# A change to a kernel

A Trainium2 kernel in raw Bass. Each change is traced through the code before it is run; then its result is given, and at the end why.

## The reference

~~~python
import numpy as np
import jax
import jax.numpy as jnp
def _softmax(x, axis=-1):
    return jax.nn.softmax(x, axis=axis)
def _gelu(x):
    return jax.nn.gelu(x, approximate=True)
def _silu(x):
    return jax.nn.silu(x)
def _sigmoid(x):
    return jax.nn.sigmoid(x)
def _layernorm(x, axis=-1, eps=1e-05):
    m = jnp.mean(x, axis=axis, keepdims=True)
    v = jnp.var(x, axis=axis, keepdims=True)
    return (x - m) / jnp.sqrt(v + eps)
def _scatter_add(tgt, idx, src, axis=0):
    return tgt.at[idx].add(src)
def _segment_sum(src, seg, n):
    return jax.ops.segment_sum(src, seg, n)
kernel_name = 'mk_adj_ffn_d1_adj_r2_3ab2ab'
def setup_inputs(seed: int=0):
    np.random.seed(seed)
    _w = jnp.asarray
    def _rec_inputs():
        import jax
        import jax.numpy as jnp
        _gk = jax.random.key(seed)
        x = -0.0002928 + 1 * jax.random.normal(jax.random.fold_in(_gk, 1), (1354, 256), jnp.float32)
        _a = jax.random.bernoulli(jax.random.fold_in(_gk, 2), 0.00295421, (1354, 1354))
        _a = jnp.logical_or(_a, jnp.swapaxes(_a, -1, -2))
        _a = jnp.logical_or(_a, jnp.eye(1354, dtype=bool))
        _af = _a.astype(jnp.float32)
        _af = _af * jax.random.uniform(jax.random.fold_in(_gk, 3), (1354, 1354), jnp.float32, 0.05, 1)
        adj = _af
        return (x, adj)
    x, adj = _rec_inputs()
    def _L0_gnn_setup():
        import jax, jax.numpy as jnp
        import numpy as np
        IN_F = 256
        OUT_F = 256
        N = 4096
        key = jax.random.key(seed)
        k1, k2, k3 = jax.random.split(key, 3)
        x = jax.random.normal(k1, (N, IN_F), dtype=jnp.float32)
        graph = jax.random.uniform(k2, (N, N), dtype=jnp.float32)
        std = float(np.sqrt(2.0 / (IN_F + OUT_F)))
        weight = jax.random.normal(k3, (IN_F, OUT_F), dtype=jnp.float32) * std
        bias = jnp.zeros((OUT_F,), dtype=jnp.float32)
        return {'x': x, 'graph': graph, 'weight': weight, 'bias': bias}
    _L0_gnn_all = _L0_gnn_setup()
    _L0_gnn_in = {k: v for k, v in _L0_gnn_all.items() if k in ('weight', 'bias')}
    del _L0_gnn_all
    def _L0_ffn_setup():
        import jax, jax.numpy as jnp
        import numpy as np
        B, S, D = (4, 1024, 256)
        E, H, K = (8, 512, 2)
        def _moe_forward(x, router_w, router_b, w1, b1, wg, bg, wv, bv, w2, b2):
            b, s, d = x.shape
            xf = x.reshape(-1, d)
            T = xf.shape[0]
            scores = xf @ router_w + router_b
            probs = jax.nn.softmax(scores, axis=-1)
            topk_p, topk_i = jax.lax.top_k(probs, K)
            gates = jnp.zeros((T, E), xf.dtype).at[jnp.arange(T)[:, None], topk_i].set(topk_p)
            h = jnp.einsum('td,edh->teh', xf, w1) + b1[None]
            gated = jax.nn.silu(jnp.einsum('teh,ehf->tef', h, wg) + bg[None]) * (jnp.einsum('teh,ehf->tef', h, wv) + bv[None])
            y = jnp.einsum('tef,efd->ted', gated, w2) + b2[None]
            out = jnp.einsum('ted,te->td', y, gates)
            return out.reshape(b, s, d)
        key = jax.random.key(seed)
        ks = jax.random.split(key, 8)
        s_in = 0.02
        return {'x': jax.random.normal(ks[0], (B, S, D), jnp.float32), 'router_w': jax.random.normal(ks[1], (D, E), jnp.float32) * s_in, 'router_b': jnp.zeros((E,), jnp.float32), 'w1': jax.random.normal(ks[2], (E, D, H), jnp.float32) * s_in, 'b1': jnp.zeros((E, H), jnp.float32), 'wg': jax.random.normal(ks[3], (E, H, H), jnp.float32) * s_in, 'bg': jnp.zeros((E, H), jnp.float32), 'wv': jax.random.normal(ks[4], (E, H, H), jnp.float32) * s_in, 'bv': jnp.zeros((E, H), jnp.float32), 'w2': jax.random.normal(ks[5], (E, H, D), jnp.float32) * s_in, 'b2': jnp.zeros((E, D), jnp.float32)}
    _L0_ffn_all = _L0_ffn_setup()
    _L0_ffn_in = {k: v for k, v in _L0_ffn_all.items() if k in ('router_w', 'router_b', 'w1', 'b1', 'wg', 'bg', 'wv', 'bv', 'w2', 'b2')}
    del _L0_ffn_all
    return {'x': x, 'adj': adj, 'L0_gnn_weight': _L0_gnn_in['weight'], 'L0_gnn_bias': _L0_gnn_in['bias'], 'L0_ffn_router_w': _L0_ffn_in['router_w'], 'L0_ffn_router_b': _L0_ffn_in['router_b'], 'L0_ffn_w1': _L0_ffn_in['w1'], 'L0_ffn_b1': _L0_ffn_in['b1'], 'L0_ffn_wg': _L0_ffn_in['wg'], 'L0_ffn_bg': _L0_ffn_in['bg'], 'L0_ffn_wv': _L0_ffn_in['wv'], 'L0_ffn_bv': _L0_ffn_in['bv'], 'L0_ffn_w2': _L0_ffn_in['w2'], 'L0_ffn_b2': _L0_ffn_in['b2']}
def reference(x, adj, L0_gnn_weight, L0_gnn_bias, L0_ffn_router_w, L0_ffn_router_b, L0_ffn_w1, L0_ffn_b1, L0_ffn_wg, L0_ffn_bg, L0_ffn_wv, L0_ffn_bv, L0_ffn_w2, L0_ffn_b2):
    import jax
    import jax.numpy as jnp
    def _L0_gnn_ref(x, graph, weight, bias):
        import jax, jax.numpy as jnp
        import numpy as np
        IN_F = 256
        OUT_F = 256
        N = 4096
        gt = graph.T
        deg = jnp.sum(gt, axis=1)
        d_inv_sqrt = deg ** (-0.5)
        norm = d_inv_sqrt[:, None] * gt * d_inv_sqrt[None, :]
        h = x @ weight
        y = norm @ h + bias
        return y
    def _L0_ffn_ref(x, router_w, router_b, w1, b1, wg, bg, wv, bv, w2, b2):
        import jax, jax.numpy as jnp
        import numpy as np
        B, S, D = (4, 1024, 256)
        E, H, K = (8, 512, 2)
        def _moe_forward(x, router_w, router_b, w1, b1, wg, bg, wv, bv, w2, b2):
            b, s, d = x.shape
            xf = x.reshape(-1, d)
            T = xf.shape[0]
            scores = xf @ router_w + router_b
            probs = jax.nn.softmax(scores, axis=-1)
            topk_p, topk_i = jax.lax.top_k(probs, K)
            gates = jnp.zeros((T, E), xf.dtype).at[jnp.arange(T)[:, None], topk_i].set(topk_p)
            h = jnp.einsum('td,edh->teh', xf, w1) + b1[None]
            gated = jax.nn.silu(jnp.einsum('teh,ehf->tef', h, wg) + bg[None]) * (jnp.einsum('teh,ehf->tef', h, wv) + bv[None])
            y = jnp.einsum('tef,efd->ted', gated, w2) + b2[None]
            out = jnp.einsum('ted,te->td', y, gates)
            return out.reshape(b, s, d)
        return _moe_forward(x, router_w, router_b, w1, b1, wg, bg, wv, bv, w2, b2)
    x = x + _L0_gnn_ref(_layernorm(x, axis=-1), adj, L0_gnn_weight, L0_gnn_bias)
    x = x + _L0_ffn_ref(_layernorm(x, axis=-1)[None], L0_ffn_router_w, L0_ffn_router_b, L0_ffn_w1, L0_ffn_b1, L0_ffn_wg, L0_ffn_bg, L0_ffn_wv, L0_ffn_bv, L0_ffn_w2, L0_ffn_b2)[0]
    return x
_drawn_inputs = setup_inputs
def setup_inputs(seed=0):
    import zlib
    import numpy as np
    out = dict(_drawn_inputs(seed))
    spreads = {'L0_gnn_bias': (0.0, 0.1),
     'L0_ffn_router_b': (0.0, 0.798),
     'L0_ffn_b1': (0.0, 0.8),
     'L0_ffn_bg': (0.0, 0.8),
     'L0_ffn_bv': (0.0, 0.8),
     'L0_ffn_b2': (0.0, 0.335)}
    factors = {'L0_ffn_router_w': 2.746,
     'L0_ffn_w1': 8.0,
     'L0_ffn_wg': 8.0,
     'L0_ffn_wv': 8.0,
     'L0_ffn_w2': 8.0}
    for name, (base, spread) in spreads.items():
        noise = np.random.default_rng([zlib.crc32(name.encode()), seed]).standard_normal(out[name].shape)
        drawn = base * np.exp(spread * noise) if base else spread * noise
        out[name] = jnp.asarray(drawn.astype(out[name].dtype))
    for name, factor in factors.items():
        out[name] = (out[name] * factor).astype(out[name].dtype)
    return out
~~~

## The kernel

This version passes the check below. Parts that the changes do not touch are left out, as marked.

~~~python
from contextlib import ExitStack
import concourse.bass as bass
from concourse import mybir
F32 = mybir.dt.float32
F16 = mybir.dt.float16
I32 = mybir.dt.int32
U32 = mybir.dt.uint32
ALU = mybir.AluOpType
ACT = mybir.ActivationFunctionType
AX = mybir.AxisListType.X
EPS = 1e-5
P = 128
S_ADJ = 1024.0
S_W = 64.0
S_X = 2.0
def gnn_moe(nc, x, adj, gnn_w, gnn_b, router_w, router_b, w1, b1, wg, bg, wv, bv, w2, b2, out, rows_dram):
    N, D = x.shape
    E, _, H = w1.shape
    NT = -(-N // P)
    KD, KH = D // P, H // P
    ROW = D + E
    MAXT = (2 * N + E * P) // P
    LIN = MAXT + NT + 3
    C_W1, C_WG, C_WV, C_W2 = 0, KD * H, KD * H + KH * H, KD * H + 2 * KH * H
    C_END = C_W2 + KH * D
    HALF = C_WV
    PIECE = 1024
    assert C_END == 2 * HALF and HALF % PIECE == 0
    PIECES = C_END // PIECE
    CONV0 = 1
    SH = S_X * S_W
    SV = SH * S_W
    H_SB = 4.0 * S_X * S_W
    D_SC = S_ADJ ** -0.5
    OUT_STORES = 16 * NT
    X_PARTS = [(0, 4), (4, N // P)]
    LN_PARTS = [(0, 4), (4, NT)]
    def rows(t):
        return min(P, N - t * P)
    ctx = ExitStack()
    with ctx:
        def sb(name, shape, dt=F32):
            return ctx.enter_context(nc.sbuf_tensor(name, shape, dt))
        def sem(name):
            return ctx.enter_context(nc.semaphore(name))
        bank = [ctx.enter_context(nc.psum_tensor(f"bank{i}", [P, 512], F32)) for i in range(8)]
        ident = sb("ident", [P, P])
        before = sb("before", [P, P], F16)
        ones = sb("ones", [P, P], F16)
        iota_p = sb("iota_p", [P, P], F16)
        iota_s = sb("iota_s", [P, E * NT], F16)
        iota_e = sb("iota_e", [P, 2, E])
        token1 = sb("token1", [P, NT])
# ... lines 54 to 58 left out
        x_sb = sb("x_sb", [P, NT, D])
# ... lines 60 to 73 left out
        mv = sb("mv", [P, NT, 2])
        var1 = sb("var1", [P, NT])
        rstd1 = sb("rstd1", [P, NT])
        xn1 = sb("xn1", [P, 2, D])
        xnT1 = sb("xnT1", [P, 2, KD, NT * P], F16)
        h_sb = sb("h_sb", [P, NT, D])
        h_hi = sb("h_hi", [P, NT, D], F16)
# ... lines 81 to 85 left out
        st2 = sb("st2", [P, 2, 6])
        mv2 = sb("mv2", [P, 2, 2])
        rstd2 = sb("rstd2", [P, 2])
        row = sb("row", [P, 4, ROW])
        xnT2 = sb("xnT2", [P, 2, KD, P])
        sc = sb("sc", [P, 2, E])
        top = sb("top", [P, 8])
# ... lines 93 to 97 left out
        ex = sb("ex", [P, 2, E])
        esum = sb("esum", [P, 2])
        erec = sb("erec", [P, 2])
# ... lines 101 to 110 left out
        tiles_below = sb("tiles_below", [1, E, E])
        first = sb("first", [1, E])
        skip = sb("skip", [1, E - 1])
        passed = xn1[0:1].rearrange("p s d -> p (s d)")[:, 0:LIN * (E - 1)].rearrange("p (t e) -> p t e", e=E - 1)
        column = sb("column", [1, LIN])
        follows = sb("follows", [1, E // 2])
        parts = sb("parts", [1, E // 2])
# ... lines 118 to 122 left out
        dst = sb("dst", [P, E * NT], U32)
        dst_of = sb("dst_of", [P, LIN], U32)
# ... lines 125 to 128 left out
        gates = sb("gates", [P, LIN, E])
# ... lines 130 to 132 left out
        def view(n, dt=F16):
            w = n * (2 if dt == F32 else 1)
            v = arena[:, used[0]:used[0] + w]
            used[0] += w
            return v.bitcast(F32) if dt == F32 else v
        xT_hi = view(KD * P).rearrange("p (k n) -> p k n", k=KD)
        xT_lo = view(KD * P).rearrange("p (k n) -> p k n", k=KD)
        hT_hi = view(KH * P).rearrange("p (k n) -> p k n", k=KH)
        hT_lo = view(KH * P).rearrange("p (k n) -> p k n", k=KH)
        silu = view(KH * P, F32).rearrange("p (k n) -> p k n", k=KH)
        gated = view(KH * P, F32).rearrange("p (k n) -> p k n", k=KH)
        y_sb = view(D, F32)
        landing = view(ROW, F32)
        xg = view(ROW, F32)
        gT_hi = view(KH * P).rearrange("p (k n) -> p k n", k=KH)
        gT_lo = view(KH * P).rearrange("p (k n) -> p k n", k=KH)
        x_in = [sem(f"x_in{n}") for n in range(3)]
# ... lines 150 to 154 left out
        row_out = [sem(f"row_out{s}") for s in range(4)]
        out_written = sem("out_written")
        summed = sem("summed")
        consts = sem("consts")
# ... lines 159 to 181 left out
        var_ready = sem("var_ready")
        rstd2_ready = sem("rstd2_ready")
        xn2_ready = sem("xn2_ready")
        xT2_psum = sem("xT2_psum")
        xT2_ready = sem("xT2_ready")
        score_psum = sem("score_psum")
        negm_ready = sem("negm_ready")
# ... lines 189 to 195 left out
        table_ready = sem("table_ready")
        src_ready = sem("src_ready")
        dst_ready = sem("dst_ready")
        w_zero = sem("w_zero")
# ... lines 200 to 202 left out
        first_copied = sem("first_copied")
        src_copied = sem("src_copied")
        dst_kept = sem("dst_kept")
        dst_copied = sem("dst_copied")
        gathered = sem("gathered")
        xg_ready = sem("xg_ready")
        xT_psum = sem("xT_psum")
        xhi_ready = sem("xhi_ready")
        x_ready = sem("x_ready")
        hid_psum = sem("hid_psum")
        hid_hi = sem("hid_hi")
# ... lines 214 to 221 left out
        y_ready = sem("y_ready")
        zero_ready = sem("zero_ready")
        block = ctx.enter_context(nc.Block())
        def expert_columns(buf, slot):
            v = buf[:, slot]
            return (v[:, C_W1:C_WG].rearrange("p (k n) -> p k n", k=KD), v[:, C_WG:C_WV].rearrange("p (k n) -> p k n", k=KH),
                    v[:, C_WV:C_W2].rearrange("p (k n) -> p k n", k=KH), v[:, C_W2:C_END].rearrange("p (k n) -> p k n", k=KH))
        def tiles_in_all(eng):
            return eng.value_load(table[0:1, E // 2:E // 2 + 1], min_val=E, max_val=MAXT)
        def expert_pair(eng, pair):
            word = eng.value_load(table[0:1, bass.ds(pair, 1)], min_val=0, max_val=(1 << 15) - 1)
            def field(value, least, most):
                return nc.s_assert_within(value, least, most, skip_runtime_bounds_check_because="the word was packed from such values")
            t0 = field(word & 63, 0, MAXT)
            n0 = field((word >> 6) & 15, 1, NT)
            n1 = field((word >> 10) & 15, 1, NT)
            t1 = nc.s_assert_within(t0 + n0, 1, MAXT, skip_runtime_bounds_check_because="all tiles together are MAXT at most")
            return [(0, 2 * pair, (2 * pair + (E - 1)) % E, t0, n0, t0 + 2),
                    (1, 2 * pair + 1, 2 * pair, t1, n1, (t1 + 2) * (word >> 14))]
# ... lines 241 to 278 left out
        def _(pool):
# ... lines 280 to 293 left out
                               pattern=[[-1, P]], channel_multiplier=1).then_inc(consts, 1)
            pool.affine_select(out=before[:], in_=ones[:], compare_op=ALU.is_gt, fill=0.0, base=0,
                               pattern=[[1, P]], channel_multiplier=-1).then_inc(consts, 1)
            pool.affine_select(out=below[:], in_=below[:], compare_op=ALU.is_gt, fill=0.0, base=0,
                               pattern=[[1, E], [-1, E]], channel_multiplier=0).then_inc(consts, 1)
            pool.memset(follows[:, E // 2 - 1:E // 2], 0.0).then_inc(consts, 1)
            for n, (a, b) in enumerate(LN_PARTS):
# ... lines 301 to 303 left out
                for t in range(a, b):
                    r = rows(t)
                    if t >= 2:
                        pool.wait_ge(xT1_psum, t - 1)
                    pool.tensor_scalar(xn1[0:r, t % 2, :], x_sb[0:r, t, :], mv[0:r, t, 0:1], rstd1[0:r, t:t + 1],
                                       ALU.subtract, ALU.mult).then_inc(xn1_ready, 1)
            for w in (w_hi, w_lo):
                pool.memset(w[:, 1, C_W2:C_END].bitcast(F32), 0.0).then_inc(w_zero, 1)
# ... lines 312 to 318 left out
            def add_bias(t):
                r = rows(t)
                pool.tensor_tensor(x_sb[0:r, t, :], x_sb[0:r, t, :], gnn_b_sb[0:r, :], ALU.add).then_inc(xb_ready, 1)
# ... lines 322 to 338 left out
                                                 w_hi[:, 0, b:b + PIECE // 2], ALU.subtract)
                    if (a + PIECE) % HALF == 0:
                        ins.then_inc(w_ready, 1)
            def gather(to):
                pool.indirect_dma_start(out=to, out_offset=None, in_=rows_dram,
                                        in_offset=bass.IndirectOffsetOnAxis(ap=src_i[:, 0:1], axis=0)).then_inc(gathered, 16)
            def gather_column(c, copied, tile, count):
                pool.tensor_copy(src_i[:], src[:, bass.ds(c, 1)]).then_inc(copied, 1)
                pool.tensor_copy(dst_of[:, bass.ds(tile + 1, 1)], dst[:, bass.ds(c, 1)]).then_inc(dst_kept, 1)
                pool.wait_ge(table_ready, 1)
                pool.wait_ge(copied, count)
                gather(landing)
            def add_rows(tile1):
                pool.wait_ge(y_ready, tile1 + 1)
                pool.wait_ge(summed, 16 * tile1 + 16)
                pool.tensor_copy(dst_i[:], dst_of[:, bass.ds(tile1, 1)]).then_inc(dst_copied, 1)
                pool.wait_ge(table_ready, 1)
                pool.wait_ge(dst_copied, tile1 + 1)
                pool.indirect_dma_start(out=out, out_offset=bass.IndirectOffsetOnAxis(ap=dst_i[:, 0:1], axis=0),
                                        in_=y_out[:], in_offset=None, compute_op=ALU.add).then_inc(summed, 16)
            for s in range(4):
                pool.wait_ge(row_out[s], 16 * len(range(s, NT, 4)))
            pool.wait_ge(src_ready, 1)
            gather(xg)
            pool.wait_ge(dst_ready, 1)
            pool.tensor_copy(dst_of[:, 1:2], dst[:, 0:1]).then_inc(dst_kept, 1)
            pool.wait_ge(table_ready, 2)
            total = tiles_in_all(pool)
            c1 = pool.value_load(columns[0:1, 1:2], min_val=0, max_val=E * NT - 1)
            pool.wait_ge(gathered, 16)
            pool.tensor_copy(gates[:, 1, :], xg[:, D:ROW])
            gather_column(c1, first_copied, 1, 1)
            pool.wait_ge(w_zero, 4)
            pool.wait_ge(out_written, OUT_STORES)
            with pool.Fori(0, total) as i:
                left, kept = i + 1, i + 2
                pool.wait_ge(dst_kept, left)
                pool.wait_ge(gathered, 16 * i + 32)
                c = pool.value_load(columns[0:1, bass.ds(kept, 1)], min_val=0, max_val=E * NT - 1)
                pool.wait_ge(table_ready, 1)
                pool.wait_ge(xT_psum, left)
                pool.tensor_copy(xg[:, 0:D], landing[:, 0:D])
                pool.tensor_copy(gates[:, bass.ds(kept, 1), :], landing[:, D:ROW].unsqueeze(1)).then_inc(xg_ready, 1)
                pool.wait_ge(xg_ready, left)
                gather_column(c, src_copied, kept, left)
                add_rows(i)
            pool.wait_ge(dst_kept, total + 1)
            add_rows(total)
# ... lines 387 to 389 left out
        def _(act):
# ... lines 391 to 394 left out
            for n, b in enumerate((b1, bg, bv)):
                act.dma_start(bias_rows[n * E * KH:(n + 1) * E * KH, :], b.rearrange("e (k p) -> (e k) p", p=P)).then_inc(small_in, 16)
            act.wait_ge(gnn_w_in, 16)
            act.wait_ge(consts, 16)
            act.activation(gnn_w_hi[:], gnn_w_sb[:], ACT.Copy, scale=S_W).then_inc(gnn_w_scaled, 1)
            def adj_hi(j):
                r = rows(j)
                act.wait_ge(adj_in[j % 4], 16 * (j // 4 + 1))
                act.activation(adj_split[0:r, 0, j, :], adj_stage[j % 4][0:r, :], ACT.Copy, scale=S_ADJ).then_inc(adj_hi_ready, 1)
            def h_copy(t):
                r = rows(t)
                act.wait_ge(h_psum, t + 1)
                act.activation(h_sb[0:r, t, :], bank[t % 2][0:r, 0:D], ACT.Copy, scale=H_SB / SH).then_inc(h_ready, 1)
            def xT1_copy(t):
                r = rows(t)
                act.wait_ge(xT1_psum, t + 1)
                act.activation(xnT1[:, 0, :, t * P:t * P + r],
                               bank[2 + t % 2][:, 0:KD * P].rearrange("p (k n) -> p k n", k=KD)[:, :, 0:r],
                               ACT.Copy, scale=S_X).then_inc(xT1_hi, 1)
# ... lines 414 to 428 left out
            def weights_hi(slot, g, piece):
                a = g * HALF + piece * PIECE
                return act.activation(w_hi[:, slot, a:a + PIECE], stage[:, a:a + PIECE], ACT.Copy, scale=S_W)
            def xT2_copy(t):
                r, s = rows(t), t % 2
                act.wait_ge(xT2_psum, t + 1)
                act.activation(xnT2[:, s, :, 0:r], bank[2][:, 0:KD * P].rearrange("p (k n) -> p k n", k=KD)[:, :, 0:r],
                               ACT.Copy).then_inc(xT2_ready, 1)
            def exps(t):
                r, s = rows(t), t % 2
                act.wait_ge(negm_ready, t + 1)
                act.activation(ex[0:r, s, :], sc[0:r, s, :], ACT.Exp, bias=neg_m[0:r, s:s + 1],
                               accum_out=esum[0:r, s:s + 1]).then_inc(exp_ready, 1)
            for t in range(NT + 1):
                if t >= 1:
                    xT2_copy(t - 1)
                if CONV0 <= t < CONV0 + PIECES:
                    g, piece = divmod(t - CONV0, PIECES // 2)
                    a = (t - CONV0) * PIECE
# ... lines 448 to 450 left out
                    act.activation(stage[:, a:a + PIECE], stage[:, a:a + PIECE], ACT.Copy, scale=S_W).then_inc(w_hi_ready, 1)
                if t >= 1:
                    exps(t - 1)
            def x_hi(i):
                act.wait_ge(xT_psum, i + 1)
                act.activation(xT_hi, bank[7][:, 0:KD * P].rearrange("p (k n) -> p k n", k=KD), ACT.Copy,
                               scale=S_X).then_inc(xhi_ready, 1)
            def weights_hi_group(e, slot, g):
                act.wait_ge(stage_in[g], 32 * e + 64)
                for piece in range(HALF // PIECE):
                    weights_hi(slot, g, piece).then_inc(w_hi_ready, 1)
            def scaled_y(i, e):
                act.wait_ge(table_ready, 1)
                act.wait_ge(y_sb_ready, i + 1)
                act.wait_ge(summed, 16 * i + 16)
                act.activation(y_out[:], y_sb, ACT.Copy, scale=gates[:, bass.ds(i, 1), bass.ds(e, 1)]).then_inc(y_ready, 1)
            def hidden(i, slot):
                for half in range(2):
                    act.wait_ge(hid_psum, 2 * i + (half + 1))
                    for m in (2 * half, 2 * half + 1):
                        ins = act.activation(hT_hi[:, m, :], bank[half][:, (m % 2) * P:(m % 2 + 1) * P], ACT.Identity,
                                             bias=bias_of[:, slot, 0, m:m + 1])
                    ins.then_inc(hid_hi, 1)
                x_hi(i + 1)
            def gated_units(i, slot):
                for f in range(KH + 1):
                    if f < KH:
                        act.wait_ge(gv_psum, KH * i + (f + 1))
                        act.activation(silu[:, f, :], bank[2 + f][:, 0:P], ACT.Silu, scale=1.0 / SV,
                                       bias=bias_of[:, slot, 1, f:f + 1]).then_inc(silu_ready, 1)
                    if f >= 1:
                        act.wait_ge(gated_f32, KH * i + f)
                        act.activation(gT_hi[:, f - 1, :], gated[:, f - 1, :], ACT.Copy,
                                       scale=1.0 / SV).then_inc(gated_hi, 1)
            act.activation(warm[:], eps[:, 0:1], ACT.Silu)
            act.wait_ge(table_ready, 1)
            x_hi(0)
            with act.Fori(0, E // 2) as pair:
                for slot, e, e_before, t0, n, split_by in expert_pair(act, pair):
                    hidden(t0, slot)
# ... lines 491 to 508 left out
        def _(dve):
            links = [0]
            def mark(ins):
                links[0] += 1
                ins.then_inc(chain, 1)
                return links[0]
            def after(marked):
                dve.wait_ge(chain, marked)
# ... lines 517 to 538 left out
            def xT1_lo(t):
                r = rows(t)
                dve.wait_ge(xT1_hi, t + 1)
                dve.scalar_tensor_tensor(out=xnT1[:, 1, :, t * P:t * P + r],
                                         in0=bank[2 + t % 2][:, 0:KD * P].rearrange("p (k n) -> p k n", k=KD)[:, :, 0:r],
                                         scalar=S_X, in1=xnT1[:, 0, :, t * P:t * P + r],
                                         op0=ALU.mult, op1=ALU.subtract).then_inc(xT1_ready, 1)
# ... lines 546 to 570 left out
            def weights_lo(slot, g, piece):
                a = g * HALF + piece * PIECE
                return dve.scalar_tensor_tensor(out=w_lo[:, slot, a:a + PIECE], in0=stage[:, a:a + PIECE], scalar=S_W,
                                                in1=w_hi[:, slot, a:a + PIECE], op0=ALU.mult, op1=ALU.subtract)
            def residual(t):
                r, s = rows(t), t % 2
                dve.wait_ge(agg_psum, t + 1)
                dve.wait_ge(xb_ready, t + 1)
                dve.scalar_tensor_tensor(out=x_sb[0:r, t, :], in0=bank[s][0:r, 0:D], scalar=dinv_out[0:r, t:t + 1],
                                         in1=x_sb[0:r, t, :], op0=ALU.mult, op1=ALU.add).then_inc(x1_ready, 1)
            def normalise(t):
                r, s = rows(t), t % 2
                dve.wait_ge(rstd2_ready, t + 1)
                if t >= 4:
                    dve.wait_ge(row_out[t % 4], 16 * (t // 4))
                dve.tensor_scalar(row[0:r, t % 4, 0:D], x_sb[0:r, t, :], mv2[0:r, s, 0:1], rstd2[0:r, s:s + 1],
                                  ALU.subtract, ALU.mult).then_inc(xn2_ready, 1)
            def token_tiles(n, c, p):
                rc, sc_, rp, sp_ = rows(max(c, 0)), c % 2, rows(max(p, 0)), p % 2
# ... lines 590 to 649 left out
                    ins.then_inc(at_ready, 1)
                if c >= 0:
                    after(c6)
                    dve.scalar_tensor_tensor(out=row[0:rc, c % 4, D:ROW], in0=ex[0:rc, sc_, :], scalar=erec[0:rc, sc_:sc_ + 1],
                                             in1=mask[0:rc, c, :], op0=ALU.mult, op1=ALU.mult).then_inc(gate_ready, 1)
            dve.wait_ge(small_in, SMALL)
            dve.wait_ge(consts, 16)
            for t in range(NT):
                token_tiles(t, t - 1, t - 2)
            token_tiles(None, NT - 1, NT - 2)
# ... lines 660 to 693 left out
            a1 = mark(dve.tensor_tensor(column[:], column[:], tile_no[:], ALU.add))
            after(a1)
            dve.tensor_scalar(columns[:], column[:], float(E * NT - 1), None, ALU.min).then_inc(table_ready, 1)
            def x_lo(i):
                dve.wait_ge(xhi_ready, i + 1)
                dve.scalar_tensor_tensor(out=xT_lo, in0=bank[7][:, 0:KD * P].rearrange("p (k n) -> p k n", k=KD), scalar=S_X,
                                         in1=xT_hi, op0=ALU.mult, op1=ALU.subtract).then_inc(x_ready, 1)
            def weights_lo_group(e, slot, g):
                n = HALF // PIECE
                if g == 0:
                    after_e = nc.s_assert_within(e + 1, 1, E - 1, skip_runtime_bounds_check_because="it runs where an expert follows")
                    dve.tensor_copy(bias_of[:, slot], biases[:, :, bass.ds(after_e, 1), :].rearrange("p b e k -> p b (e k)"))
                for piece in range(n):
                    dve.wait_ge(w_hi_ready, 2 * n * e + (2 * n + g * n + piece + 1))
                    ins = weights_lo(slot, g, piece)
                ins.then_inc(w_ready, 1)
            def finish_y(i, e):
                dve.wait_ge(y_psum, i + 1)
                dve.scalar_tensor_tensor(out=y_sb, in0=bank[6][:, 0:D], scalar=1.0 / S_W,
                                         in1=b2_sb[:, bass.ds(e, 1), :].rearrange("p e d -> p (e d)"),
                                         op0=ALU.mult, op1=ALU.add).then_inc(y_sb_ready, 1)
            def hidden(i, slot, e_before):
                for half in range(2):
                    dve.wait_ge(hid_hi, 2 * i + (half + 1))
                    for m in (2 * half, 2 * half + 1):
                        ins = dve.scalar_tensor_tensor(out=hT_lo[:, m, :], in0=bank[half][:, (m % 2) * P:(m % 2 + 1) * P],
                                                       scalar=bias_of[:, slot, 0, m:m + 1], in1=hT_hi[:, m, :],
                                                       op0=ALU.add, op1=ALU.subtract)
                    ins.then_inc(hid_ready, 1)
                x_lo(i + 1)
                finish_y(i, e_before)
            def gated_units(i, slot):
                for f in range(KH + 1):
                    if f < KH:
                        dve.wait_ge(silu_ready, KH * i + (f + 1))
                        dve.scalar_tensor_tensor(out=gated[:, f, :], in0=bank[2 + f][:, P:2 * P], scalar=bias_of[:, slot, 2, f:f + 1],
                                                 in1=silu[:, f, :], op0=ALU.add, op1=ALU.mult).then_inc(gated_f32, 1)
                    if f >= 1:
                        dve.wait_ge(gated_hi, KH * i + f)
                        dve.scalar_tensor_tensor(out=gT_lo[:, f - 1, :], in0=gated[:, f - 1, :], scalar=1.0 / SV,
                                                 in1=gT_hi[:, f - 1, :], op0=ALU.mult, op1=ALU.subtract).then_inc(gated_ready, 1)
            x_lo(0)
            dve.wait_ge(b2_in, 16)
            with dve.Fori(0, E // 2) as pair:
                for slot, e, e_before, t0, n, split_by in expert_pair(dve, pair):
# ... lines 739 to 755 left out
        def _(pe):
            def three(o, a_hi, a_lo, b_hi, b_lo, start, stop):
                pe.matmul(o, a_hi, b_hi, start=start, stop=False, skip_group_check=True)
                pe.matmul(o, a_hi, b_lo, start=False, stop=False, skip_group_check=True)
                return pe.matmul(o, a_lo, b_hi, start=False, stop=stop, skip_group_check=True)
            pe.wait_ge(consts, 16)
            def xT1(t):
                r = rows(t)
                pe.wait_ge(xn1_ready, t + 1)
                if t >= 2:
                    pe.wait_ge(xT1_ready, t - 1)
                for k in range(KD):
                    ins = pe.transpose(bank[2 + t % 2][:, k * P:k * P + r], xn1[0:r, t % 2, k * P:(k + 1) * P], ident[0:r, 0:r])
                ins.then_inc(xT1_psum, 1)
            def h_rows(t):
                r = rows(t)
                pe.wait_ge(xT1_ready, t + 1)
                if t == 0:
                    pe.wait_ge(dve_consts, 1)
                if t >= 2:
                    pe.wait_ge(h_ready, t - 1)
                for k in range(KD):
                    ins = three(bank[t % 2][0:r, 0:D], xnT1[:, 0, k, t * P:t * P + r], xnT1[:, 1, k, t * P:t * P + r],
                                gnn_w_hi[:, k, :], gnn_w_lo[:, k, :], k == 0, k == KD - 1)
                ins.then_inc(h_psum, 1)
# ... lines 781 to 815 left out
            def xT2(t):
                r, s = rows(t), t % 2
                pe.wait_ge(xn2_ready, t + 1)
                if t >= 1:
                    pe.wait_ge(xT2_ready, t)
                for k in range(KD):
                    ins = pe.transpose(bank[2][:, k * P:k * P + r], row[0:r, t % 4, k * P:(k + 1) * P], ident[0:r, 0:r])
                ins.then_inc(xT2_psum, 1)
            def score(t):
                r, s = rows(t), t % 2
                pe.wait_ge(xT2_ready, t + 1)
                if t >= 1:
                    pe.wait_ge(negm_ready, t)
                for k in range(KD):
                    ins = pe.matmul(bank[3][0:r, 0:E], xnT2[:, s, k, 0:r], router_w_sb[:, k, :], start=(k == 0), stop=(k == KD - 1))
                ins.then_inc(score_psum, 1)
            def ranks(t):
                r = rows(t)
                pe.wait_ge(mask_ready, t + 1)
                if t >= 1:
                    pe.wait_ge(at_ready, t)
                pe.matmul(bank[4][0:r, 0:E], before[0:r, 0:r], mask[0:r, t, :], start=True, stop=False)
                pe.matmul(bank[4][0:r, 0:E], ones[:, 0:r], seen[:, t, :], start=False, stop=True).then_inc(rank_psum, 1)
            def listing(t):
                r, s = rows(t), t % 2
                pe.wait_ge(at_ready, t + 1)
                for k in range(2):
                    ins = pe.matmul(bank[5][:, 0:E * NT], at_p[0:r, s, k, :], at_c[0:r, s, k, :],
                                    start=(t == 0 and k == 0), stop=(t == NT - 1 and k == 1), skip_group_check=True)
                ins.then_inc(list_psum, 1)
            def routing(t):
                score(t - 1)
                if t >= 2:
                    ranks(t - 2)
                if t >= 3:
                    listing(t - 3)
# ... lines 852 to 856 left out
            listing(NT - 2)
            listing(NT - 1)
            pe.matmul(bank[4][:, 0:E], ones[:, :], seen[:, NT, :], start=True, stop=True).then_inc(count_psum, 1)
            def xT(i, rows_there):
                pe.wait_ge(*rows_there)
                for k in range(KD):
                    ins = pe.transpose(bank[7][:, k * P:(k + 1) * P], xg[:, k * P:(k + 1) * P], ident[:, :])
                ins.then_inc(xT_psum, 1)
            pe.wait_ge(bias_ready, 1)
            pe.wait_ge(w_zero, 4)
            xT(0, (gathered, 16))
            pe.wait_ge(table_ready, 1)
            def output_layer(i, slot):
                w2_h, w2_l = expert_columns(w_hi, slot)[3], expert_columns(w_lo, slot)[3]
                for f in range(KH):
                    pe.wait_ge(gated_ready, KH * i + (f + 1))
                    ins = three(bank[6][:, 0:D], gT_hi[:, f, :], gT_lo[:, f, :], w2_h[:, f, :], w2_l[:, f, :],
                                f == 0, f == KH - 1)
                ins.then_inc(y_psum, 1)
            def expert_tile(i, e, slot, slot_before):
                w1_h, wg_h, wv_h, _ = expert_columns(w_hi, slot)
                w1_l, wg_l, wv_l, _ = expert_columns(w_lo, slot)
                pe.wait_ge(w_ready, 2 * e + 2)
                pe.wait_ge(x_ready, i + 1)
                for half in range(2):
                    for m in (2 * half, 2 * half + 1):
                        for k in range(KD):
                            c = slice(m * P, (m + 1) * P)
                            ins = three(bank[half][:, (m % 2) * P:(m % 2 + 1) * P], w1_h[:, k, c], w1_l[:, k, c],
                                        xT_hi[:, k, :], xT_lo[:, k, :], m % 2 == 0 and k == 0, k == KD - 1)
                    ins.then_inc(hid_psum, 1)
                xT(i + 1, (xg_ready, i + 1))
                output_layer(i, slot_before)
                def gate_value(f, k):
                    c = slice(f * P, (f + 1) * P)
                    three(bank[2 + f][:, 0:P], wg_h[:, k, c], wg_l[:, k, c], hT_hi[:, k, :], hT_lo[:, k, :], k == 0, k == KH - 1)
                    return three(bank[2 + f][:, P:2 * P], wv_h[:, k, c], wv_l[:, k, c], hT_hi[:, k, :], hT_lo[:, k, :],
                                 False, k == KH - 1)
# ... lines 895 to 911 left out
SMALL = 16 * 6
_INS = ["x", "adj", "L0_gnn_weight", "L0_gnn_bias", "L0_ffn_router_w", "L0_ffn_router_b", "L0_ffn_w1", "L0_ffn_b1",
        "L0_ffn_wg", "L0_ffn_bg", "L0_ffn_wv", "L0_ffn_bv", "L0_ffn_w2", "L0_ffn_b2"]
def kernel(**inputs):
# ... lines 916 to 920 left out
    arrays, args = {}, []
    for name in _INS:
        a = _np.ascontiguousarray(inputs[name])
        arrays[f"in_{name}"] = a
        args.append(nc.dram_tensor(f"in_{name}", a.shape, _mybir.dt.from_np(a.dtype), kind="ExternalInput").ap())
    n, d = inputs["x"].shape
    e = inputs["L0_ffn_b1"].shape[0]
    args.append(nc.dram_tensor("out", (n + P, d), _mybir.dt.float32, kind="ExternalOutput").ap())
    args.append(nc.dram_tensor("rows", (n, d + e), _mybir.dt.float32, kind="Internal").ap())
    gnn_moe(nc, *args)
    r = _run(nc, [arrays], core_ids=[0])
    return r.results[0]["out"][:n]
~~~

## The check

Each version is built for the chip and then run in the instruction-level simulator with its race detector on. The run must end, and the outputs must be finite and agree with the reference within bounds. A version can fail by a data race, a semaphore race, a deadlock, NaN or inf, wrong values, a read of memory that it has not written, or a refusal by the build. The simulator fills memory that was never written with NaN and refuses most reads of bytes that still belong to an earlier tile. The race detector takes semaphore waits and drains, with what follows from them, as order. Queue order serves between TensorE's matmuls and transposes, except in the row-tile case below; on another engine it does not order a compute instruction's write after an earlier compute instruction's read, whatever the distance. It also counts as data races, when nothing orders them, two engines on one PSUM bank and 32-partition quadrant, reads included; two matmuls from different row tiles of one tiling mode into one bank and quadrant; and two Pool instructions in which different Q7 cores both read or both write the same 16 partitions, the cores being counted from each operand's start partition. A wait on an engine's compute instruction covers its earlier compute instructions. Most reads of SBUF or PSUM bytes last written under another tensor's name are refused, padding included.

## Change 1, to the kernel above

~~~diff
--- before.py
+++ after.py
@@ -12,13 +12,13 @@
 P = 128
 S_ADJ = 1024.0
 S_W = 64.0
-S_X = 2.0
+S_X = 1.0
 def gnn_moe(nc, x, adj, gnn_w, gnn_b, router_w, router_b, w1, b1, wg, bg, wv, bv, w2, b2, out, rows_dram):
     N, D = x.shape
     E, _, H = w1.shape
     NT = -(-N // P)
     KD, KH = D // P, H // P
-    ROW = D + E
+    ROW = 2 * D + 2 * E
     MAXT = (2 * N + E * P) // P
     LIN = MAXT + NT + 3
     C_W1, C_WG, C_WV, C_W2 = 0, KD * H, KD * H + KH * H, KD * H + 2 * KH * H
@@ -47,6 +47,7 @@
         ident = sb("ident", [P, P])
         before = sb("before", [P, P], F16)
         ones = sb("ones", [P, P], F16)
+        ident_half = sb("ident_half", [P, P], F16)
         iota_p = sb("iota_p", [P, P], F16)
         iota_s = sb("iota_s", [P, E * NT], F16)
         iota_e = sb("iota_e", [P, 2, E])
@@ -74,7 +75,7 @@
         mv = sb("mv", [P, NT, 2])
         var1 = sb("var1", [P, NT])
         rstd1 = sb("rstd1", [P, NT])
-        xn1 = sb("xn1", [P, 2, D])
+        xn = sb("xn", [P, 2, D])
         xnT1 = sb("xnT1", [P, 2, KD, NT * P], F16)
         h_sb = sb("h_sb", [P, NT, D])
         h_hi = sb("h_hi", [P, NT, D], F16)
@@ -86,7 +87,7 @@
         st2 = sb("st2", [P, 2, 6])
         mv2 = sb("mv2", [P, 2, 2])
         rstd2 = sb("rstd2", [P, 2])
-        row = sb("row", [P, 4, ROW])
+        row = sb("row", [P, 4, ROW], F16)
         xnT2 = sb("xnT2", [P, 2, KD, P])
         sc = sb("sc", [P, 2, E])
         top = sb("top", [P, 8])
@@ -111,7 +112,7 @@
         tiles_below = sb("tiles_below", [1, E, E])
         first = sb("first", [1, E])
         skip = sb("skip", [1, E - 1])
-        passed = xn1[0:1].rearrange("p s d -> p (s d)")[:, 0:LIN * (E - 1)].rearrange("p (t e) -> p t e", e=E - 1)
+        passed = xn[0:1].rearrange("p s d -> p (s d)")[:, 0:LIN * (E - 1)].rearrange("p (t e) -> p t e", e=E - 1)
         column = sb("column", [1, LIN])
         follows = sb("follows", [1, E // 2])
         parts = sb("parts", [1, E // 2])
@@ -142,8 +143,8 @@
         silu = view(KH * P, F32).rearrange("p (k n) -> p k n", k=KH)
         gated = view(KH * P, F32).rearrange("p (k n) -> p k n", k=KH)
         y_sb = view(D, F32)
-        landing = view(ROW, F32)
-        xg = view(ROW, F32)
+        landing = view(ROW)
+        xT_bank = bank[7][:, 0:KD * P].bitcast(F16).rearrange("p (k n) -> p k n", n=P)
         gT_hi = view(KH * P).rearrange("p (k n) -> p k n", k=KH)
         gT_lo = view(KH * P).rearrange("p (k n) -> p k n", k=KH)
         x_in = [sem(f"x_in{n}") for n in range(3)]
@@ -182,6 +183,7 @@
         var_ready = sem("var_ready")
         rstd2_ready = sem("rstd2_ready")
         xn2_ready = sem("xn2_ready")
+        row_hi = sem("row_hi")
         xT2_psum = sem("xT2_psum")
         xT2_ready = sem("xT2_ready")
         score_psum = sem("score_psum")
@@ -205,7 +207,6 @@
         dst_kept = sem("dst_kept")
         dst_copied = sem("dst_copied")
         gathered = sem("gathered")
-        xg_ready = sem("xg_ready")
         xT_psum = sem("xT_psum")
         xhi_ready = sem("xhi_ready")
         x_ready = sem("x_ready")
@@ -294,6 +295,8 @@
                                pattern=[[-1, P]], channel_multiplier=1).then_inc(consts, 1)
             pool.affine_select(out=before[:], in_=ones[:], compare_op=ALU.is_gt, fill=0.0, base=0,
                                pattern=[[1, P]], channel_multiplier=-1).then_inc(consts, 1)
+            pool.affine_select(out=ident_half[:], in_=ones[:], compare_op=ALU.is_equal, fill=0.0, base=0,
+                               pattern=[[-1, P]], channel_multiplier=1).then_inc(consts, 1)
             pool.affine_select(out=below[:], in_=below[:], compare_op=ALU.is_gt, fill=0.0, base=0,
                                pattern=[[1, E], [-1, E]], channel_multiplier=0).then_inc(consts, 1)
             pool.memset(follows[:, E // 2 - 1:E // 2], 0.0).then_inc(consts, 1)
@@ -305,7 +308,7 @@
                     r = rows(t)
                     if t >= 2:
                         pool.wait_ge(xT1_psum, t - 1)
-                    pool.tensor_scalar(xn1[0:r, t % 2, :], x_sb[0:r, t, :], mv[0:r, t, 0:1], rstd1[0:r, t:t + 1],
+                    pool.tensor_scalar(xn[0:r, t % 2, :], x_sb[0:r, t, :], mv[0:r, t, 0:1], rstd1[0:r, t:t + 1],
                                        ALU.subtract, ALU.mult).then_inc(xn1_ready, 1)
             for w in (w_hi, w_lo):
                 pool.memset(w[:, 1, C_W2:C_END].bitcast(F32), 0.0).then_inc(w_zero, 1)
@@ -339,15 +342,17 @@
                                                  w_hi[:, 0, b:b + PIECE // 2], ALU.subtract)
                     if (a + PIECE) % HALF == 0:
                         ins.then_inc(w_ready, 1)
-            def gather(to):
-                pool.indirect_dma_start(out=to, out_offset=None, in_=rows_dram,
+            def gather():
+                pool.indirect_dma_start(out=landing, out_offset=None, in_=rows_dram,
                                         in_offset=bass.IndirectOffsetOnAxis(ap=src_i[:, 0:1], axis=0)).then_inc(gathered, 16)
-            def gather_column(c, copied, tile, count):
+            def next_tile(c, kept, copied, count, left):
+                pool.tensor_copy(gates[:, bass.ds(kept, 1), :], landing[:, 2 * D:ROW].bitcast(F32).unsqueeze(1))
+                pool.tensor_copy(dst_of[:, bass.ds(kept + 1, 1)], dst[:, bass.ds(c, 1)]).then_inc(dst_kept, 1)
                 pool.tensor_copy(src_i[:], src[:, bass.ds(c, 1)]).then_inc(copied, 1)
-                pool.tensor_copy(dst_of[:, bass.ds(tile + 1, 1)], dst[:, bass.ds(c, 1)]).then_inc(dst_kept, 1)
                 pool.wait_ge(table_ready, 1)
                 pool.wait_ge(copied, count)
-                gather(landing)
+                pool.wait_ge(xT_psum, left)
+                gather()
             def add_rows(tile1):
                 pool.wait_ge(y_ready, tile1 + 1)
                 pool.wait_ge(summed, 16 * tile1 + 16)
@@ -359,28 +364,22 @@
             for s in range(4):
                 pool.wait_ge(row_out[s], 16 * len(range(s, NT, 4)))
             pool.wait_ge(src_ready, 1)
-            gather(xg)
+            gather()
             pool.wait_ge(dst_ready, 1)
             pool.tensor_copy(dst_of[:, 1:2], dst[:, 0:1]).then_inc(dst_kept, 1)
             pool.wait_ge(table_ready, 2)
             total = tiles_in_all(pool)
             c1 = pool.value_load(columns[0:1, 1:2], min_val=0, max_val=E * NT - 1)
+            pool.wait_ge(w_zero, 4)
             pool.wait_ge(gathered, 16)
-            pool.tensor_copy(gates[:, 1, :], xg[:, D:ROW])
-            gather_column(c1, first_copied, 1, 1)
-            pool.wait_ge(w_zero, 4)
+            next_tile(c1, 1, first_copied, 1, 1)
             pool.wait_ge(out_written, OUT_STORES)
             with pool.Fori(0, total) as i:
-                left, kept = i + 1, i + 2
-                pool.wait_ge(dst_kept, left)
+                done, kept = i + 1, i + 2
+                pool.wait_ge(dst_kept, done)
                 pool.wait_ge(gathered, 16 * i + 32)
                 c = pool.value_load(columns[0:1, bass.ds(kept, 1)], min_val=0, max_val=E * NT - 1)
-                pool.wait_ge(table_ready, 1)
-                pool.wait_ge(xT_psum, left)
-                pool.tensor_copy(xg[:, 0:D], landing[:, 0:D])
-                pool.tensor_copy(gates[:, bass.ds(kept, 1), :], landing[:, D:ROW].unsqueeze(1)).then_inc(xg_ready, 1)
-                pool.wait_ge(xg_ready, left)
-                gather_column(c, src_copied, kept, left)
+                next_tile(c, kept, src_copied, done, kept)
                 add_rows(i)
             pool.wait_ge(dst_kept, total + 1)
             add_rows(total)
@@ -395,7 +394,7 @@
             for n, b in enumerate((b1, bg, bv)):
                 act.dma_start(bias_rows[n * E * KH:(n + 1) * E * KH, :], b.rearrange("e (k p) -> (e k) p", p=P)).then_inc(small_in, 16)
             act.wait_ge(gnn_w_in, 16)
-            act.wait_ge(consts, 16)
+            act.wait_ge(consts, 17)
             act.activation(gnn_w_hi[:], gnn_w_sb[:], ACT.Copy, scale=S_W).then_inc(gnn_w_scaled, 1)
             def adj_hi(j):
                 r = rows(j)
@@ -439,8 +438,15 @@
                 act.wait_ge(negm_ready, t + 1)
                 act.activation(ex[0:r, s, :], sc[0:r, s, :], ACT.Exp, bias=neg_m[0:r, s:s + 1],
                                accum_out=esum[0:r, s:s + 1]).then_inc(exp_ready, 1)
+            def row_halves(t):
+                r = rows(t)
+                act.wait_ge(xn2_ready, t + 1)
+                if t >= 4:
+                    act.wait_ge(row_out[t % 4], 16 * (t // 4))
+                act.activation(row[0:r, t % 4, 0:D], xn[0:r, t % 2, :], ACT.Copy, scale=S_X).then_inc(row_hi, 1)
             for t in range(NT + 1):
                 if t >= 1:
+                    row_halves(t - 1)
                     xT2_copy(t - 1)
                 if CONV0 <= t < CONV0 + PIECES:
                     g, piece = divmod(t - CONV0, PIECES // 2)
@@ -453,8 +459,7 @@
                     exps(t - 1)
             def x_hi(i):
                 act.wait_ge(xT_psum, i + 1)
-                act.activation(xT_hi, bank[7][:, 0:KD * P].rearrange("p (k n) -> p k n", k=KD), ACT.Copy,
-                               scale=S_X).then_inc(xhi_ready, 1)
+                act.activation(xT_hi, xT_bank[:, 0:KD], ACT.Copy).then_inc(xhi_ready, 1)
             def weights_hi_group(e, slot, g):
                 act.wait_ge(stage_in[g], 32 * e + 64)
                 for piece in range(HALF // PIECE):
@@ -581,9 +586,9 @@
             def normalise(t):
                 r, s = rows(t), t % 2
                 dve.wait_ge(rstd2_ready, t + 1)
-                if t >= 4:
-                    dve.wait_ge(row_out[t % 4], 16 * (t // 4))
-                dve.tensor_scalar(row[0:r, t % 4, 0:D], x_sb[0:r, t, :], mv2[0:r, s, 0:1], rstd2[0:r, s:s + 1],
+                if t >= 2:
+                    dve.wait_ge(xT2_psum, t - 1)
+                dve.tensor_scalar(xn[0:r, s, :], x_sb[0:r, t, :], mv2[0:r, s, 0:1], rstd2[0:r, s:s + 1],
                                   ALU.subtract, ALU.mult).then_inc(xn2_ready, 1)
             def token_tiles(n, c, p):
                 rc, sc_, rp, sp_ = rows(max(c, 0)), c % 2, rows(max(p, 0)), p % 2
@@ -650,10 +655,13 @@
                     ins.then_inc(at_ready, 1)
                 if c >= 0:
                     after(c6)
-                    dve.scalar_tensor_tensor(out=row[0:rc, c % 4, D:ROW], in0=ex[0:rc, sc_, :], scalar=erec[0:rc, sc_:sc_ + 1],
+                    dve.wait_ge(row_hi, c + 1)
+                    dve.scalar_tensor_tensor(out=row[0:rc, c % 4, D:2 * D], in0=xn[0:rc, sc_, :], scalar=S_X,
+                                             in1=row[0:rc, c % 4, 0:D], op0=ALU.mult, op1=ALU.subtract)
+                    dve.scalar_tensor_tensor(out=row[0:rc, c % 4, 2 * D:ROW].bitcast(F32), in0=ex[0:rc, sc_, :], scalar=erec[0:rc, sc_:sc_ + 1],
                                              in1=mask[0:rc, c, :], op0=ALU.mult, op1=ALU.mult).then_inc(gate_ready, 1)
             dve.wait_ge(small_in, SMALL)
-            dve.wait_ge(consts, 16)
+            dve.wait_ge(consts, 17)
             for t in range(NT):
                 token_tiles(t, t - 1, t - 2)
             token_tiles(None, NT - 1, NT - 2)
@@ -695,9 +703,8 @@
             after(a1)
             dve.tensor_scalar(columns[:], column[:], float(E * NT - 1), None, ALU.min).then_inc(table_ready, 1)
             def x_lo(i):
-                dve.wait_ge(xhi_ready, i + 1)
-                dve.scalar_tensor_tensor(out=xT_lo, in0=bank[7][:, 0:KD * P].rearrange("p (k n) -> p k n", k=KD), scalar=S_X,
-                                         in1=xT_hi, op0=ALU.mult, op1=ALU.subtract).then_inc(x_ready, 1)
+                dve.wait_ge(xT_psum, i + 1)
+                dve.tensor_copy(xT_lo, xT_bank[:, KD:2 * KD]).then_inc(x_ready, 1)
             def weights_lo_group(e, slot, g):
                 n = HALF // PIECE
                 if g == 0:
@@ -758,14 +765,14 @@
                 pe.matmul(o, a_hi, b_hi, start=start, stop=False, skip_group_check=True)
                 pe.matmul(o, a_hi, b_lo, start=False, stop=False, skip_group_check=True)
                 return pe.matmul(o, a_lo, b_hi, start=False, stop=stop, skip_group_check=True)
-            pe.wait_ge(consts, 16)
+            pe.wait_ge(consts, 17)
             def xT1(t):
                 r = rows(t)
                 pe.wait_ge(xn1_ready, t + 1)
                 if t >= 2:
                     pe.wait_ge(xT1_ready, t - 1)
                 for k in range(KD):
-                    ins = pe.transpose(bank[2 + t % 2][:, k * P:k * P + r], xn1[0:r, t % 2, k * P:(k + 1) * P], ident[0:r, 0:r])
+                    ins = pe.transpose(bank[2 + t % 2][:, k * P:k * P + r], xn[0:r, t % 2, k * P:(k + 1) * P], ident[0:r, 0:r])
                 ins.then_inc(xT1_psum, 1)
             def h_rows(t):
                 r = rows(t)
@@ -819,7 +826,7 @@
                 if t >= 1:
                     pe.wait_ge(xT2_ready, t)
                 for k in range(KD):
-                    ins = pe.transpose(bank[2][:, k * P:k * P + r], row[0:r, t % 4, k * P:(k + 1) * P], ident[0:r, 0:r])
+                    ins = pe.transpose(bank[2][:, k * P:k * P + r], xn[0:r, s, k * P:(k + 1) * P], ident[0:r, 0:r])
                 ins.then_inc(xT2_psum, 1)
             def score(t):
                 r, s = rows(t), t % 2
@@ -857,14 +864,16 @@
             listing(NT - 2)
             listing(NT - 1)
             pe.matmul(bank[4][:, 0:E], ones[:, :], seen[:, NT, :], start=True, stop=True).then_inc(count_psum, 1)
-            def xT(i, rows_there):
-                pe.wait_ge(*rows_there)
-                for k in range(KD):
-                    ins = pe.transpose(bank[7][:, k * P:(k + 1) * P], xg[:, k * P:(k + 1) * P], ident[:, :])
+            def xT(i):
+                pe.wait_ge(gathered, 16 * i + 16)
+                for part in range(2):
+                    for k in range(KD):
+                        a = part * D + k * P
+                        ins = pe.transpose(xT_bank[:, part * KD + k], landing[:, a:a + P], ident_half[:, :])
                 ins.then_inc(xT_psum, 1)
             pe.wait_ge(bias_ready, 1)
             pe.wait_ge(w_zero, 4)
-            xT(0, (gathered, 16))
+            xT(0)
             pe.wait_ge(table_ready, 1)
             def output_layer(i, slot):
                 w2_h, w2_l = expert_columns(w_hi, slot)[3], expert_columns(w_lo, slot)[3]
@@ -877,6 +886,7 @@
                 w1_h, wg_h, wv_h, _ = expert_columns(w_hi, slot)
                 w1_l, wg_l, wv_l, _ = expert_columns(w_lo, slot)
                 pe.wait_ge(w_ready, 2 * e + 2)
+                pe.wait_ge(xhi_ready, i + 1)
                 pe.wait_ge(x_ready, i + 1)
                 for half in range(2):
                     for m in (2 * half, 2 * half + 1):
@@ -885,7 +895,7 @@
                             ins = three(bank[half][:, (m % 2) * P:(m % 2 + 1) * P], w1_h[:, k, c], w1_l[:, k, c],
                                         xT_hi[:, k, :], xT_lo[:, k, :], m % 2 == 0 and k == 0, k == KD - 1)
                     ins.then_inc(hid_psum, 1)
-                xT(i + 1, (xg_ready, i + 1))
+                xT(i + 1)
                 output_layer(i, slot_before)
                 def gate_value(f, k):
                     c = slice(f * P, (f + 1) * P)
@@ -926,7 +936,7 @@
     n, d = inputs["x"].shape
     e = inputs["L0_ffn_b1"].shape[0]
     args.append(nc.dram_tensor("out", (n + P, d), _mybir.dt.float32, kind="ExternalOutput").ap())
-    args.append(nc.dram_tensor("rows", (n, d + e), _mybir.dt.float32, kind="Internal").ap())
+    args.append(nc.dram_tensor("rows", (n, 2 * d + 2 * e), _mybir.dt.float16, kind="Internal").ap())
     gnn_moe(nc, *args)
     r = _run(nc, [arrays], core_ids=[0])
     return r.results[0]["out"][:n]
~~~

### Trace

1. The diff in order.
- `S_X` goes 2.0 to 1.0; `ROW` goes D+E=264 fp32 to 2D+2E=528, now fp16.
- `ident_half` is a new [128,128] fp16 buffer, 256 B per partition.
- `xn1` becomes `xn`, also used for the second layernorm; `passed` aliases it.
- `row` is fp16. `landing` is `view(ROW)`. `xg` is gone. `xT_bank` is an fp16 view of bank 7.
- `row_hi` is added and `xg_ready` removed.
- Pool adds one `affine_select`; the `consts` waits go 16 to 17.
- Pool's `gather`/`next_tile` replace the copy into `xg`.
- ACT adds `row_halves`; `x_hi` is a plain copy of `xT_bank[:, 0:KD]`.
- DVE: `normalise` writes `xn`, token_tiles writes low halves and gates, and `x_lo` waits on `xT_psum` and copies `xT_bank[:, KD:2 * KD]`.
- PE: `xT` does four fp16 transposes from `landing`, and `expert_tile` adds a wait on `xhi_ready`.
- The DRAM `rows` tensor is (n, 528) fp16.

2. Sizes. A row was 264·4=1056 B and is 528·2=1056 B, so `row` and the DRAM rows keep their bytes. `landing` keeps 528 fp16 columns of the arena, and `gT_hi` moves down by 528. `ident_half` adds 256 B; the total cannot be formed from the printed lines. The gates start at fp16 column 512, byte 1024, with 16 fp16 columns = 8 fp32 = E. Address alignment for fp32 holds within the slot, and slot stride 1056 is a multiple of 4.

3. Is the new transpose legal? `xT_bank` takes 256 fp32 columns, 1024 B, as 512 fp16 = 4 blocks of 128. Input, identity and output are fp16. The Trainium skill's PSUM page says that transposes write the input dtype uncast, and that 2-byte elements land properly with unit step and even, 4-byte-aligned runs; each block is 128 elements at a 256 B step. ACT and DVE only read that fp16 view, which any dtype allows. Legal.

4. Does `consts` reach 17? One increment was added on Pool. `ones` feeds `before` by the same read, so the new select has a written source. The count agrees.

5. `row` slots. `row_halves(4)` waits `row_out[0]` at 16, which needs the store of tile 0, which needs gates from `exps(0)`; ACT issues `exps(0)` at t=1 and `row_halves(4)` at t=5. No cycle. DVE writes `D:2 * D` only after `row_hi >= c+1`, so it inherits the slot's freedom from ACT and has the high half complete. For t=10, r=74; both halves use 74 rows. The store lines are left out, yet the gate write comes last and carries `gate_ready`, which covers the low half before it.

6. `xn` slots. `normalise(2)` waits `xT2_psum >= 1`, closing PE's read of tile 0. ACT's read of tile 0 ends at `row_hi=1`, which DVE waits for in the trip with c=0. DVE's own read of `xn` slot 0 precedes the instruction carrying `gate_ready`. Where in token_tiles `normalise` stands, and which chain waits lie between, is left out; this stays open. Pool's first-layer writes to `xn` end before aggregation, through PE's transposes and `agg_psum`. At the end, `passed` overwrites partition 0 after DVE has waited `row_hi=11`; PE's last transpose precedes the score it depends on.

7. Pool loop by numbers. Before the loop: gather tile 0, `gathered=16`; `next_tile(c1, 1, first_copied, 1, 1)` copies gates of tile 0 to index 1, dst of tile 1 to index 2, then waits `xT_psum >= 1` and gathers tile 1. PE's `xT(0)` needs only `gathered >= 16`, `w_zero` and `bias_ready`, all before this; `w_zero` comes from Pool earlier. No cycle.
Trip i=0: `gathered >= 32`, gates index 2 = tile 1, dst index 3 = tile 2, `src_copied >= 1`, `xT_psum >= 2`, gather tile 2. PE issues `xT(1)` inside `expert_tile(0)` after its hidden matmuls, with `gathered >= 32`. The path to it needs no `y_ready` from this trip.
Trip i=5: `gathered >= 112`, `xT_psum >= 7`; PE's `xT(6)` waits 112. Agrees.
Last trip: `xT_psum >= total+1`, supplied by `xT(total)` in the last tile. The gather overwriting `landing` is ordered after PE by `xT_psum`, and after Pool's gates copy because the wait on `copied` covers earlier Pool instructions. The removed `xg_ready` has no remaining waiter.

8. Values. The row holds the high half S_X·xn and the remainder in fp16; transposing fp16 is exact, and `H_SB`, `SH` and `SV` derive from `S_X`. The first layer follows the same constant. Nothing here points to wrong values.

9. Bank 7, writer against readers. `xT(i+1)` follows `pe.wait_ge(xhi_ready, i + 1)` and `pe.wait_ge(x_ready, i + 1)`, so PE overwrites after both readers of tile i have finished. That pair closes.

10. Bank 7, reader against reader. ACT: `act.wait_ge(xT_psum, i + 1)`, then it reads `xT_bank[:, 0:KD]`. DVE: `dve.wait_ge(xT_psum, i + 1)`, then it reads `xT_bank[:, KD:2 * KD]`. The columns are disjoint, bytes 0-511 and 512-1023, but both are in the same 2 KiB bank on all 128 partitions. Formerly `dve.wait_ge(xhi_ready, i + 1)` put DVE behind ACT. Does anything else?
For i=0: ACT runs `act.wait_ge(table_ready, 1)` then `x_hi(0)`; DVE has issued the `table_ready` increments and runs `x_lo(0)` next. No edge leads from ACT's read to DVE's, and none from DVE's to ACT's: the `xT_psum` increment releases both.
For i+1: ACT increments `hid_hi` to 2i+2, then `x_hi(i + 1)`; DVE waits `hid_hi >= 2i+2`, does two more instructions, then `x_lo(i + 1)`. The increment comes before ACT's bank 7 read, so it does not cover it. DVE's `hid_ready` is consumed by PE, and its later products return to ACT only after ACT's `x_hi(i + 1)` is already issued.
PE's new `xhi_ready` wait orders PE only. The Trainium skill's PSUM page states that ScalarE and VectorE reads of one bank and quadrant collide, even at disjoint columns, and that the ordering must be by bank × quadrant.

11. Remaining: `xT_lo` for tile i+1 is written after `hid_hi` 2i+2, itself after `hid_psum` 2i+2, so PE has finished reading it.

12. Forecast. The build should accept the operands, no wait lacks an increment, and the values look right. The unordered ACT and DVE reads of bank 7 exist for every tile on every schedule, from tile 0 on; the `xn` reuse in step 6 is only an open matter. The race detector is expected to report the bank conflict first.

Verdict before the run: it fails with a data race (chance of passing: 4 in 100).

### Result

The version produced NaN or inf.

~~~text
NonfiniteError: row has 8 nan elements, 0.011837121212121212%
~~~

## Trying a fix

The message counts 8 NaN elements in `row`; 8 over 0.011837121212121212% is 67584 = 128 * 528, one full slot read as fp16. Columns 512 to 527 hold E = 8 fp32 gates written through `bitcast(F32)`. The low 16 bits of a finite fp32 gate may have all five fp16 exponent bits set, which reads as fp16 NaN or inf. The likely reader is the left-out row store; the F16 declarations of `row`, `landing` and `rows` set this off. The transfer needs an element type under which every payload is finite. Fp32 words serve: a finite fp16 in the upper half never gives an all-ones fp32 exponent, and the gates keep their own type. The halves then need fp16 views only where computed. Step 10's separate bank 7 fault also needs its ACT-to-DVE wait back.

~~~diff
--- before.py
+++ after.py
@@ -19,5 +19,5 @@
     NT = -(-N // P)
     KD, KH = D // P, H // P
-    ROW = 2 * D + 2 * E
+    ROW = D + E
     MAXT = (2 * N + E * P) // P
     LIN = MAXT + NT + 3
@@ -88,5 +88,5 @@
         mv2 = sb("mv2", [P, 2, 2])
         rstd2 = sb("rstd2", [P, 2])
-        row = sb("row", [P, 4, ROW], F16)
+        row = sb("row", [P, 4, ROW])
         xnT2 = sb("xnT2", [P, 2, KD, P])
         sc = sb("sc", [P, 2, E])
@@ -144,5 +144,6 @@
         gated = view(KH * P, F32).rearrange("p (k n) -> p k n", k=KH)
         y_sb = view(D, F32)
-        landing = view(ROW)
+        landing_half = view(2 * ROW)
+        landing = landing_half.bitcast(F32)
         xT_bank = bank[7][:, 0:KD * P].bitcast(F16).rearrange("p (k n) -> p k n", n=P)
         gT_hi = view(KH * P).rearrange("p (k n) -> p k n", k=KH)
@@ -347,5 +348,5 @@
                                         in_offset=bass.IndirectOffsetOnAxis(ap=src_i[:, 0:1], axis=0)).then_inc(gathered, 16)
             def next_tile(c, kept, copied, count, left):
-                pool.tensor_copy(gates[:, bass.ds(kept, 1), :], landing[:, 2 * D:ROW].bitcast(F32).unsqueeze(1))
+                pool.tensor_copy(gates[:, bass.ds(kept, 1), :], landing[:, D:ROW].unsqueeze(1))
                 pool.tensor_copy(dst_of[:, bass.ds(kept + 1, 1)], dst[:, bass.ds(c, 1)]).then_inc(dst_kept, 1)
                 pool.tensor_copy(src_i[:], src[:, bass.ds(c, 1)]).then_inc(copied, 1)
@@ -444,5 +445,5 @@
                 if t >= 4:
                     act.wait_ge(row_out[t % 4], 16 * (t // 4))
-                act.activation(row[0:r, t % 4, 0:D], xn[0:r, t % 2, :], ACT.Copy, scale=S_X).then_inc(row_hi, 1)
+                act.activation(row[0:r, t % 4, 0:D // 2].bitcast(F16), xn[0:r, t % 2, :], ACT.Copy, scale=S_X).then_inc(row_hi, 1)
             for t in range(NT + 1):
                 if t >= 1:
@@ -657,7 +658,7 @@
                     after(c6)
                     dve.wait_ge(row_hi, c + 1)
-                    dve.scalar_tensor_tensor(out=row[0:rc, c % 4, D:2 * D], in0=xn[0:rc, sc_, :], scalar=S_X,
-                                             in1=row[0:rc, c % 4, 0:D], op0=ALU.mult, op1=ALU.subtract)
-                    dve.scalar_tensor_tensor(out=row[0:rc, c % 4, 2 * D:ROW].bitcast(F32), in0=ex[0:rc, sc_, :], scalar=erec[0:rc, sc_:sc_ + 1],
+                    dve.scalar_tensor_tensor(out=row[0:rc, c % 4, D // 2:D].bitcast(F16), in0=xn[0:rc, sc_, :], scalar=S_X,
+                                             in1=row[0:rc, c % 4, 0:D // 2].bitcast(F16), op0=ALU.mult, op1=ALU.subtract)
+                    dve.scalar_tensor_tensor(out=row[0:rc, c % 4, D:ROW], in0=ex[0:rc, sc_, :], scalar=erec[0:rc, sc_:sc_ + 1],
                                              in1=mask[0:rc, c, :], op0=ALU.mult, op1=ALU.mult).then_inc(gate_ready, 1)
             dve.wait_ge(small_in, SMALL)
@@ -704,5 +705,5 @@
             dve.tensor_scalar(columns[:], column[:], float(E * NT - 1), None, ALU.min).then_inc(table_ready, 1)
             def x_lo(i):
-                dve.wait_ge(xT_psum, i + 1)
+                dve.wait_ge(xhi_ready, i + 1)
                 dve.tensor_copy(xT_lo, xT_bank[:, KD:2 * KD]).then_inc(x_ready, 1)
             def weights_lo_group(e, slot, g):
@@ -870,5 +871,5 @@
                     for k in range(KD):
                         a = part * D + k * P
-                        ins = pe.transpose(xT_bank[:, part * KD + k], landing[:, a:a + P], ident_half[:, :])
+                        ins = pe.transpose(xT_bank[:, part * KD + k], landing_half[:, a:a + P], ident_half[:, :])
                 ins.then_inc(xT_psum, 1)
             pe.wait_ge(bias_ready, 1)
@@ -937,5 +938,5 @@
     e = inputs["L0_ffn_b1"].shape[0]
     args.append(nc.dram_tensor("out", (n + P, d), _mybir.dt.float32, kind="ExternalOutput").ap())
-    args.append(nc.dram_tensor("rows", (n, 2 * d + 2 * e), _mybir.dt.float16, kind="Internal").ap())
+    args.append(nc.dram_tensor("rows", (n, d + e), _mybir.dt.float32, kind="Internal").ap())
     gnn_moe(nc, *args)
     r = _run(nc, [arrays], core_ids=[0])
~~~

Each row stays 1056 bytes, now 264 fp32 words in `row`, DRAM and `landing`, with the same halves inside the first 256 words. The store and gather then meet finite words only. Left-out lines see the shapes they had before the change. The wait on `xhi_ready` separates the two bank 7 readers and adds no cycle. Remaining risks are a view that the build refuses and the `xn` reuse whose surrounding waits are left out. Chance of passing: 83 in 100.

The patched version passed the check.

The run confirms that fp32 carriers pass; the patched version was not run on a chip. The carrier hunks only quiet the finiteness check: the same bytes move. The `xhi_ready` wait in `x_lo` mends bank 7 but was not tested alone; it gives up the overlap of the two reads. PE's own `xhi_ready` wait is now implied by `x_ready`. That the left-out store is the reader stays a guess.

## Why change 1 failed

The deciding rule is inferred from the message, its count and the patch that passed: data are judged finite under the dtype in which they are read, whatever type wrote them. Before the change `row`, `landing` and `rows` were fp32 throughout, so every word was read as what it was. For this failure only the checker objects: the DMA skill page makes an equal-dtype DMA a plain copy, and Pool reads the gates back with `.bitcast(F32)`. On a chip this is not run.

The trace in hindsight. The gap is in step 2, whose figures hold. It checked bytes and alignment ("`row` and the DRAM rows keep their bytes") and never asked under which dtype those bytes are read. Step 8's "Nothing here points to wrong values" and step 12's "the values look right" stopped at the arithmetic. The fp16 declarations beside the `.bitcast(F32)` gate write, with a check that fails on NaN, pointed to it: two nonzero gates on 128 rows give 256 low halves. With about 1 in 32 having an all-ones fp16 exponent, about 8 were to be expected.

Step 10's collision is a separate fault that the code supports, and the PSUM skill page says that such reads collide on a chip. No run reported it: the first ended on the NaN, and the patched version orders the reads again by `dve.wait_ge(xhi_ready, i + 1)`. Step 12 expected it first, although the row tiles are written and read before any expert tile.

To carry over. When a change has bytes read under another float type than the one that wrote them, as with fp32 words in an fp16 buffer moved under fp16, check every element so read for NaN and inf patterns under this simulator's finiteness check, besides size and alignment. Here the low 16 bits of the gates gave them. Declaring the carrier fp32 and viewing finite fp16 halves inside it avoids them.
